# A change to a kernel

A Trainium2 kernel in raw Bass. Each change is traced through the code before it is run; then its result is given, and at the end why.

## The inputs

The reference program's inputs, by name, type and shape:

~~~text
x: float32 [16, 512, 512]
ctx_1024: float32 [16, 77, 512]
L0_xattn_pe: float32 [1024, 128]
L0_xattn_W_in: float32 [512, 512]
L0_xattn_b_in: float32 [512]
L0_xattn_g_ln: float32 [512]
L0_xattn_beta_ln: float32 [512]
L0_xattn_Wp1: float32 [128, 640]
L0_xattn_bp1: float32 [640]
L0_xattn_Wp2: float32 [640, 512]
L0_xattn_bp2: float32 [512]
L0_xattn_a: float32 [1]
L0_xattn_g1: float32 [512]
L0_xattn_be1: float32 [512]
L0_xattn_W1a: float32 [512, 1024]
L0_xattn_b1a: float32 [1024]
L0_xattn_W1b: float32 [1024, 512]
L0_xattn_b1b: float32 [512]
L0_xattn_g2: float32 [512]
L0_xattn_be2: float32 [512]
L0_xattn_W2a: float32 [512, 1024]
L0_xattn_b2a: float32 [1024]
L0_xattn_W2b: float32 [1024, 512]
L0_xattn_b2b: float32 [512]
L0_ffn_w_router: float32 [512]
L0_ffn_W1: float32 [512, 2048]
L0_ffn_b1: float32 [2048]
L0_ffn_W2: float32 [2048, 512]
L0_ffn_b2: float32 [512]
~~~

## The kernel

This version passes the check below. Parts that the changes do not touch are left out, as marked.

~~~python
import math
from collections import namedtuple
from contextlib import ExitStack
import concourse.bass as bass
from concourse import mybir
ALU = mybir.AluOpType
ACT = mybir.ActivationFunctionType
F32 = mybir.dt.float32
F32R = mybir.dt.float32r
I32 = mybir.dt.int32
U32 = mybir.dt.uint32
P = 128
EPS = 1e-5
D = 512
KC = D // P
NB, S = 16, 512
NT = S // P
F = 1024
NF = F // P
FM = 2048
NFM = FM // P
# ... lines 22 to 34 left out
GROWS = 2 * (EDGES[-1] + P) + PAD
DH = D // 2
ZPH = [len(range(ph, CTX, 2)) for ph in range(2)]
# ... lines 38 to 43 stand in the diff
class LayerNorm:
    def __init__(self, nc, sb, sem, name, const):
        self.nc, self.const = nc, const
# ... lines 47 to 56 left out
        self.shift = sb(name + "_shift", [P, NT])
# ... lines 58 to 66 left out
    def pool(self, pool, n, shift=False):
        pool.wait_ge(self.s_mv, NT * n + NT)
        self.nc.gpsimd.tensor_tensor(self.veps[:, :], self.mv[:, :, 1], self.const[:, 1, :],
                                     ALU.add).then_inc(self.s_veps, 1)
# ... lines 71 to 73 left out
        if shift:
# ... lines 75 to 78 left out
            self.nc.gpsimd.tensor_tensor(self.shift[:, :], self.const[:, 2, :], self.prod[:, :],
                                         ALU.subtract).then_inc(self.s_shift, 1)
class DoubleLayerNorm:
    def __init__(self, nc, sb, sem, name, const):
# ... lines 83 to 88 left out
        self.shift = sb(name + "_shift", [P, 2, NT])
# ... lines 90 to 103 left out
    def pool(self, pool, n):
        pool.wait_ge(self.s_mv, NT * n + NT)
        self.nc.gpsimd.tensor_tensor(self.veps[:, 0, :], self.mv[:, :, 1], self.const[:, 1, :], ALU.add)\
            .then_inc(self.s_veps, 1)
        self.nc.gpsimd.tensor_scalar(self.veps[:, 1, :], self.mv[:, :, 1], 1.0 + EPS, EPS * EPS, ALU.mult, ALU.add)\
# ... lines 109 to 117 left out
        for k in range(2):
            pool.wait_ge(self.s_prod, 2 * n + 1 + k)
            self.nc.gpsimd.tensor_tensor(self.shift[:, k, :], self.const[:, 2, :], self.prod[:, k, :],
# ... lines 121 to 123 left out
class Halves:
    def __init__(self, nc, sem, name, src, hi, lo, raw, scale=None, parts=1):
# ... lines 126 to 129 left out
        self.s_lo = sem(f"{name}_split")
# ... lines 131 to 138 left out
    def split_hi(self, act, k):
        self.loaded(act, k)
        scale = {} if self.scale is None else {"scale": self.scale[:, k:k + 1]}
        self.nc.scalar.activation(self.hi[:, k], self.raw[:, k], ACT.Copy, **scale).then_inc(self.s_hi, 1)
    def split_lo(self, dve, k, nth=None, on=None):
        dve.wait_ge(self.s_hi, (k if nth is None else nth) + 1)
        hi = self.hi[:, k].bitcast(F32)
        if self.scale is None:
            op = (on or self.nc.vector).tensor_tensor(self.lo[:, k], self.raw[:, k], hi, ALU.subtract)
        else:
            op = self.nc.vector.scalar_tensor_tensor(self.lo[:, k], self.raw[:, k], self.scale[:, k:k + 1],
                                                     hi, ALU.mult, ALU.subtract)
        op.then_inc(self.s_lo, 1)
def bias_chunk(pe, out, raw, beta, k):
    for h in range(2):
        last = pe.matmul(out[h][0:1, :], beta[:, k:k + 1], raw[:, h * 512:(h + 1) * 512],
                         start=(k == 0), stop=(k == KC - 1), skip_group_check=True)
# ... lines 156 to 158 left out
def product(pe, out, terms, last=True):
# ... lines 160 to 163 left out
class Room:
    def __init__(self, nc, at, end):
        self.nc, self.at, self.end = nc, at, end
    def take(self, name, shape, dt=F32, line=32):
        at = -(-self.at // line) * line
        self.at = at + math.prod(shape[1:]) * 4
        assert self.at <= self.end, (name, self.at, self.end)
        return self.nc.alloc_sbuf_tensor_at(name, shape, dt, offset=at)
def cut3(flat, at, k, n):
    return flat[:, at:at + k * n].rearrange("p (k n) -> p k n", k=k)
LINE = 256
# ... lines 175 to 191 left out
def setup(nc, T, weights, spectra, tables, fz, s_fz, b1, zhi, zlo, gpad, const, s_g2, X0, s_x0,
          b_cols, s_bcols, ln0, b_b1, s_b_b1, ident, s_id, s_const):
    with ExitStack() as ctx:
# ... lines 195 to 203 left out
        ct = [h[:, :, 0:ZROWS] for h in weights.halves(0, KC, ZPAD)]
        win = weights.halves(2 * KC * ZPAD, KC, D)
# ... lines 206 to 217 left out
        m_ct = Halves(nc, sem, "context", T["ctxT"], *ct, parts=KC)
# ... lines 219 to 222 left out
        m_w1 = Halves(nc, sem, "w1a", T["W1a"], *w1, scale=g1c, parts=2)
        m_w2 = Halves(nc, sem, "w1b", T["W1b"], *w2, parts=4)
# ... lines 225 to 227 left out
        s_w2a = [sem(f"w2a_loaded{k}") for k in range(KC)]
# ... lines 229 to 255 left out
        s_cols = sem("columns_loaded")
# ... lines 257 to 285 left out
        def _(sp):
            m_wp1.load(sp)
            m_pet.load(sp)
            sp.dma_start(ident, T["ident"]).then_inc(s_id, 16)
# ... lines 290 to 304 left out
            sp.dma_start(g1c[:, :], T["g1"]).then_inc(s_cols, 16)
            sp.dma_start(be1c[:, :], T["be1"]).then_inc(s_cols, 16)
            sp.dma_start(b1c[:, :], T["b1a"]).then_inc(s_cols, 16)
# ... lines 308 to 373 left out
        def _(act):
# ... lines 375 to 380 left out
            def hidden(n):
                f, m = HID[n]
                act.wait_ge(s_hid, n + 1)
                nc.scalar.activation(ps[n % R][:, :], ps[n % R][:, :], ACT.Silu,
                                     bias=bp1[:, f:f + 1]).then_inc(s_silu, 1)
# ... lines 386 to 430 left out
            act.wait_ge(s_cols, 48)
# ... lines 432 to 452 left out
        def _(dve):
# ... lines 454 to 487 left out
            def z_affine(n):
# ... lines 489 to 492 left out
                nc.vector.scalar_tensor_tensor(at, at, rstd[0:r, k:k + 1], vec["beta_ln"][0:r, :],
                                               ALU.mult, ALU.add).then_inc(s_n, 1)
# ... lines 495 to 537 left out
            def copy_bias(c, banks):
                dve.wait_ge(s_b, KC * c + KC)
# ... lines 540 to 544 left out
            for k in range(KC):
                dve.wait_ge(s_b, KC + k + 1)
# ... lines 547 to 550 left out
            nc.vector.tensor_tensor(b_b1[:, :], bps[0][:, 0:NF], b_cols[2][:, :], ALU.add).then_inc(s_b_b1, 1)
# ... lines 552 to 554 left out
            nc.vector.tensor_tensor(b1[:, :], zps[0][:, 0:NF], b1c[:, :], ALU.add).then_inc(s_bout, 1)
        @block.tensor
        def _(pe):
# ... lines 558 to 600 left out
            pe.wait_ge(m_wp1.s_lo, 1)
            pe.wait_ge(m_pet.s_lo, 1)
            for n in range(NH - 2):
                hidden(n)
            pe.wait_ge(m_wp2.s_lo, KH)
# ... lines 606 to 610 left out
            pe.wait_ge(m_win.s_lo, KC)
            pe.wait_ge(m_ct.s_lo, KC)
            pe.wait_ge(m_dft.s_lo, 1)
# ... lines 614 to 627 left out
            pe.wait_ge(s_cols, 48)
            for k in range(KC):
                m_w1.loaded(pe, k)
                bias_chunk(pe, zps, m_w1.raw[:, k], be1c, k).then_inc(s_b, 1)
            bias_to_column(0, bps[0])
            bias_to_column(1, zps[0])
class FfnRoom:
    def __init__(self, nc, ctx, sem, room):
# ... lines 636 to 648 left out
        self.s_t = sem("transposed")
        self.s_thi = sem("transposed_hi_done")
        self.s_xT = sem("input_ready")
class Ffn:
    def __init__(self, nc, room, nf, func, w1, w2, b1, units_before, tiles_before, turned_before=0):
        self.turned_before = turned_before
        self.nc, self.nf, self.func, self.w1, self.w2, self.b1 = nc, nf, func, w1, w2, b1
        self.xT, self.hid, self.acc, self.up, self.side = room.xT, room.hid, room.acc, room.up, room.side
        self.s_up, self.s_act, self.s_hi, self.s_hid, self.s_down = room.s_up, room.s_act, room.s_hi, room.s_hid, room.s_down
        self.s_acc, self.s_sum, self.s_hat, self.s_t, self.s_thi, self.s_xT = \
# ... lines 659 to 666 left out
    def turned(self, u):
        return NT * (self.turned_before + u)
# ... lines 669 to 706 left out
    def transpose(self, pe, src, ident, t):
        for k in range(KC):
            last = pe.transpose(self.side[t % 2][:, k * P:(k + 1) * P], src[:, k * P:(k + 1) * P], ident)
        last.then_inc(self.s_t, 1)
    def activate(self, act, u, f):
        self.activate_up(act, u, f)
        self.hidden_hi(act, u, f)
    def activate_up(self, act, u, f):
        act.wait_ge(self.s_up, self.tiles(u) + f + 1)
        self.nc.scalar.activation(self.up[f % 2][:, :], self.up[f % 2][:, :], self.func,
                                  bias=self.b1[:, f:f + 1]).then_inc(self.s_act, 1)
# ... lines 718 to 722 left out
    def input_hi(self, act, u, t):
        act.wait_ge(self.s_t, self.turned(u) + t + 1)
        side = self.side[t % 2][:, :].rearrange("p (k n) -> p k n", k=KC)
        self.nc.scalar.activation(self.xT[0][:, :, t * P:(t + 1) * P], side, ACT.Copy).then_inc(self.s_thi, 1)
    def hidden_lo(self, dve, u, f):
        dve.wait_ge(self.s_hi, self.tiles(u) + f + 1)
        self.nc.vector.tensor_tensor(self.hid[1][:, f % 2, :], self.up[f % 2][:, :],
                                     self.hid[0][:, f % 2, :].bitcast(F32), ALU.subtract)\
            .then_inc(self.s_hid, 1)
# ... lines 732 to 742 left out
class Turned:
    def __init__(self, nc, sem, name, ffn, src, blocks, moved):
        self.nc, self.ffn, self.src, self.blocks, self.moved = nc, ffn, src, blocks, moved
# ... lines 746 to 756 left out
    def move(self, sp):
        blocks = self.blocks.rearrange("p (k j n) -> p k j n", k=KC, j=4)
        for i in range(NT):
            for j in range(4):
                sp.dma_start(self.moved[32 * j:32 * j + 32, :, i * P:(i + 1) * P],
                             blocks[32 * i:32 * i + 32, :, j, :]).then_inc(self.s_moved, 16)
    def input_hi(self, act, k):
        self.nc.scalar.activation(self.ffn.xT[0][:, k, :], self.moved[:, k, :], ACT.Copy).then_inc(self.ffn.s_thi, 1)
    def input_lo(self, dve, u, k):
        dve.wait_ge(self.ffn.s_thi, self.ffn.rows(u) + k + 1)
        self.nc.vector.tensor_tensor(self.ffn.xT[1][:, k, :], self.moved[:, k, :], self.ffn.xT[0][:, k, :].bitcast(F32),
# ... lines 768 to 770 left out
    for par in range(2):
        body(par, 0, par, par == 0, False)
    with eng.Fori(1, n - 1) as i:
        for par in range(2):
            body(2 * i + par, i, par, False, False)
    for par in range(2):
# ... lines 777 to 779 left out
def ffn_weights(weights):
    return weights.halves(0, KC, F), weights.halves(2 * KC * F, NF, D)
def stage_a_tables(tables):
    return tables.halves(0, 1, 4 * P)
def stage_a(nc, sem, room, T, weights, spectra, tables, fz, s_fz, ffn, hat, s_g2, X0, s_x0, X1, s_ys, zhi, zlo, y_dram,
            ident, next_w1, s_y0, ln0, next_ln):
    inv = stage_a_tables(tables)
    G = filter_spectra(spectra)
    X = [X0, X1]
    SLOTS = 4
    pr = [room.take(f"a_pr{h}", [P, SLOTS, D], F32R, LINE) for h in "hl"]
    zn = room.take("a_zn", [P, 2, D], F32R, LINE)
    b2 = room.take("a_b2", [P, D])
    zs = room.take("a_zs", [P, 4, D])
    ta = [room.take(f"a_ta{n}", [P, D]) for n in range(2)]
    tb = [room.take(f"a_tb{n}", [P, D]) for n in range(2)]
    conv = room.take("a_conv", [P, 2, D])
# ... lines 797 to 799 left out
    s_x = [[sem(f"x_loaded{p}_{h}") for h in range(2)] for p in range(2)]
# ... lines 801 to 811 left out
    s_r = sem("ffn_output_done")
# ... lines 813 to 820 left out
    def sync(sp):
# ... lines 822 to 828 left out
        def store_y(b, par, h):
            sp.dma_start(one(y_rows, b, h), X[par][:, half[h], :]).then_inc(s_ys[par], 16)
        def load_x(b, i, par, first, h):
            if not first:
                sp.wait_ge(s_ys[1 - par], 32 * (i + par) - 16 + 16 * h)
            sp.dma_start(X[1 - par][:, half[h], :], one(x_rows, b + 1, h)).then_inc(s_x[1 - par][h], 16)
        def body(b, i, par, first, last):
# ... lines 836 to 844 left out
            if last:
                sp.wait_ge(s_ys[0], 32 * (NB // 2))
                sp.dma_start(X[0][:, :, :], y_dram.rearrange("b (t p) d -> b p t d", p=P)[0]).then_inc(s_y0, 16)
                sp.wait_ge(s_pc, STEPS * NP * b + STEPS * 3 + MULT_AT[3])
                next_w1.load(sp)
# ... lines 850 to 853 left out
    def rest_sync(sp):
        for h in range(2):
            sp.wait_ge(s_y, NT * (NB - 1) + 2 * h + 2)
            sp.dma_start(one(y_rows, NB - 1, h), X[1][:, half[h], :]).then_inc(s_ys[1], 16)
    def gpsimd(pool):
        def add_bias(n, par):
            for t in range(NT):
                pool.wait_ge(s_xn, NT * n + t + 1)
                nc.gpsimd.tensor_tensor(X[par][:, t, :], X[par][:, t, :], b2[:, :], ALU.add).then_inc(s_xb, 1)
        pool.wait_ge(s_vec, 16)
        add_bias(0, 0)
        def body(b, i, par, first, last):
            if last:
                next_ln.pool(pool, 0, shift=True)
            else:
                ln0.pool(pool, b + 1)
                add_bias(b + 1, 1 - par)
        batches_loop(pool, body)
    def scalar(act):
        def next_hat_tile(t):
# ... lines 874 to 876 left out
            if t >= 2:
                act.wait_ge(ffn.s_t, NT * NB + t - 1)
            nc.scalar.activation(hat[:, t % 2, :], X[0][:, t, :], ACT.Identity, bias=next_ln.shift[:, t:t + 1],
                                 scale=next_ln.rstd[:, t:t + 1]).then_inc(s_hat, 1)
        def hat_tile(n, par, t):
            if t == 0:
                act.wait_ge(ln0.s_shift, 2 * n + 2)
            if t >= 2:
                act.wait_ge(ffn.s_t, NT * n + t - 1)
            nc.scalar.activation(hat[:, t % 2, :], X[par][:, t, :], ACT.Identity, bias=ln0.shift[:, 1, t:t + 1],
                                 scale=ln0.rstd[:, 1, t:t + 1]).then_inc(s_hat, 1)
        def normalise(n, par, t):
            nc.scalar.activation(X[par][:, t, :], X[par][:, t, :], ACT.Identity, bias=ln0.shift[:, 0, t:t + 1],
                                 scale=ln0.rstd[:, 0, t:t + 1]).then_inc(s_xn, 1)
        def z_copy(b, n, first=False):
# ... lines 892 to 907 left out
        hat_tile(0, 0, 0)
        hat_tile(0, 0, 1)
        ffn.input_hi(act, 0, 0)
        ffn.input_hi(act, 0, 1)
        hat_tile(0, 0, 2)
        hat_tile(0, 0, 3)
# ... lines 914 to 919 left out
        def body(b, i, par, first, last):
            for f in range(NF):
                ffn.activate_up(act, b, f)
# ... lines 923 to 928 stand in the diff
                    z_copy(b, 3, first)
                if f in (2, 3, 4, 6):
                    product_hi(b, par, (2, 3, 4, 6).index(f), first)
                if f == 6 and last:
                    next_hat_tile(0)
                    next_hat_tile(1)
                if f == 6 and not last:
# ... lines 936 to 949 stand in the diff
                product_hi(b, par, 4, first)
# ... lines 951 to 957 stand in the diff
                z_copy(b + 1, 0)
                z_copy(b + 1, 1)
            product_hi(b, par, 5, first)
# ... lines 961 to 968 left out
    def output(dve, b, par, t):
        dve.wait_ge(s_xb, NT * b + t + 1)
        ffn.output_summed(dve, b, t)
        nc.vector.tensor_tensor(X[par][:, t, :], ffn.acc[t][:, :], X[par][:, t, :], ALU.add).then_inc(s_r, 1)
    def y(dve, b, par, t):
# ... lines 974 to 979 left out
        nc.vector.tensor_tensor(X[par][:, t, :], by, X[par][:, t, :], ALU.mult).then_inc(s_y, 1)
    def outputs(dve, b, par):
        for t in range(NT):
            output(dve, b, par, t)
        dve.wait_ge(s_r, NT * b + NT)
# ... lines 985 to 988 left out
    def vector(dve):
        def part(b, par, k, first):
# ... lines 991 to 1001 left out
            def add(term):
                nc.vector.tensor_tensor(acc, acc, term, ALU.add).then_inc(s_pc, 1)
# ... lines 1004 to 1010 left out
            if j == 1:
# ... lines 1012 to 1015 left out
                add(t0)
                if p >= 1:
                    product_lo(dve, b, par, p - 1)
            if j == 2:
                dve.wait_ge(s_pc, done + 4)
                multiply(3, t0)
                add(t1)
            if j == 3:
                dve.wait_ge(s_pc, done + 6)
                add(t0)
# ... lines 1026 to 1028 left out
        def body(b, i, par, first, last):
            for f in range(NF):
                ffn.hidden_lo(dve, b, f)
                if f == 1 and not first:
                    y(dve, b - 1, 1 - par, 2)
# ... lines 1034 to 1045 stand in the diff
                    dve.wait_ge(s_y0, 16)
                    next_ln.dve(dve, X[0], 0)
                if f in (3, 4) and not last:
# ... lines 1049 to 1054 stand in the diff
                outputs(dve, b, par)
        batches_loop(dve, body)
    def rest_outputs(dve):
# ... lines 1058 to 1069 left out
    def tensor(pe):
# ... lines 1071 to 1080 left out
        def transpose(n, t):
            pe.wait_ge(s_hat, NT * n + t + 1)
            ffn.transpose(pe, hat[:, t % 2, :], ident, t)
# ... lines 1084 to 1089 left out
        def body(b, i, par, first, last):
            for f in range(NF):
# ... lines 1092 to 1110 left out
            ffn.down_product(pe, b, NF - 2)
# ... lines 1112 to 1114 left out
            ffn.down_product(pe, b, NF - 1)
# ... lines 1116 to 1121 left out
    return Stage(sync, gpsimd, scalar, vector, tensor), (rest_sync, rest_outputs, rest_y, rest_inverse), (s_pc, STEPS * NP * NB, s_y)
class Ranking:
    def __init__(self, nc, large, sb, sem, scratch, const, ident):
        self.nc, self.ident = nc, ident
        self.x1, self.us = (large(n, [P, NT, D]) for n in ("x1", "u"))
# ... lines 1127 to 1131 left out
        self.sc, self.rk = sb("scores", [P, NT]), sb("ranks", [P, NT])
# ... lines 1133 to 1140 left out
        self.s_x1 = sem("x1_done")
# ... lines 1142 to 1154 left out
    def normalise(self, act, n, first=False):
# ... lines 1156 to 1158 left out
        for t in range(NT):
            self.nc.scalar.activation(self.xm[:, t, :], self.x1[:, t, :], ACT.Identity,
                                      bias=self.ln.shift[:, t:t + 1], scale=self.ln.rstd[:, t:t + 1])\
                .then_inc(self.s_xm, 1)
    def x1_stats(self, dve, n):
        dve.wait_ge(self.s_x1, NT * n + NT)
        self.ln.dve(dve, self.x1, n)
    def scores(self, dve, n, tiles):
        for t in tiles:
            dve.wait_ge(self.s_xm, NT * n + t + 1)
            self.nc.vector.tensor_tensor_reduce(self.junk, self.xm[:, t, :], self.wr, 1.0, 0.0, ALU.mult, ALU.add,
# ... lines 1170 to 1173 left out
    def count(self, dve, n, t, spread):
        if t == 0:
            dve.wait_ge(self.s_st, n + 1)
        self.nc.vector.tensor_scalar(self.junk, spread, self.sc[:, t:t + 1], None, ALU.is_gt, ALU.add,
# ... lines 1178 to 1184 left out
    def ranks(self, dve, n):
        v, at = self.nc.vector, bass.ds(n * NT, NT)
        v.tensor_tensor(self.rk[:, :], self.cnt[:, 0, :], self.cnt[:, 1, :], ALU.add).then_inc(self.s_rk, 1)
        dve.wait_ge(self.s_rk, n + 1)
        v.tensor_tensor(self.row[:, :], self.rk[:, :], self.base[:, at], ALU.add).then_inc(self.s_row, 1)
# ... lines 1190 to 1192 left out
    def post(self, pool, n, first=False):
        if not first:
            pool.wait_ge(self.s_us, 16 * n)
        for t in range(NT):
            pool.wait_ge(self.s_xm, NT * n + t + 1)
            self.nc.gpsimd.tensor_tensor(self.us[:, t, :], self.x1[:, t, :], self.xm[:, t, :], ALU.add)\
# ... lines 1199 to 1204 left out
    def scatter(self, pool, n, xs_dram):
# ... lines 1206 to 1208 left out
        for t in range(NT):
            pool.indirect_dma_start(xs_dram[:, :], bass.IndirectOffsetOnAxis(ap=self.row[:, t:t + 1], axis=0),
                                    self.rec[:, t, :], None).then_inc(self.s_sct, 16)
    def spread_scores(self, pe, n, side):
        pe.wait_ge(self.s_scb, NT * n + NT)
        for t in range(NT):
            last = pe.transpose(side[:, t * P:(t + 1) * P], self.scb[:, t, :], self.ident)
        last.then_inc(self.s_st, 1)
def stage_b(nc, sem, X, T, m_w1, m_w2, ffn, next_ffn, b1, s_b1, s_cols, next_w1, Y, s_ys, s_y0, s_sel,
            y_dram, out, xs_dram, ident, ln0, hat, rk, rest, a_done, Yt, hats, blocks, moved):
# ... lines 1219 to 1221 left out
    sel = Y[0]
    td = Turned(nc, sem, "next", ffn, Yt, blocks, moved)
# ... lines 1224 to 1226 left out
    s_x = sem("x_loaded")
    s_hat = ffn.s_hat
    s_yb = sem("y_bias_added")
    s_r = sem("ffn_output_done")
# ... lines 1231 to 1236 left out
    def sync(sp):
        sp.wait_ge(ffn.s_up, ffn.tiles(0))
        m_w2.load(sp)
# ... lines 1240 to 1243 left out
        sp.dma_start(Y[1][:, :, :], one(y_dram, 1)).then_inc(s_yl[1], 16)
# ... lines 1245 to 1248 left out
        def body(b, i, par, first, last):
            if not first:
                sp.wait_ge(rk.s_x1, NT * b)
            sp.dma_start(X[:, :, :], one(T["x"], b)).then_inc(s_x, 16)
# ... lines 1253 to 1255 left out
            elif not last:
                sp.wait_ge(s_r, NT * b)
                sp.dma_start(Y[1 - par][:, :, :], one(y_dram, b + 1)).then_inc(s_yl[1 - par], 16)
# ... lines 1259 to 1263 left out
            else:
                sp.wait_ge(s_r, NT * b)
                sp.wait_ge(rk.s_sct, 16 * NT * 2)
                load_routed(sp, xs_dram, sel, 0, s_sel)
                sp.wait_ge(ffn.s_xT, ffn.rows(b) + NT)
                next_w1.load(sp)
# ... lines 1270 to 1273 left out
    def gpsimd(pool):
        def add_bias(n, i, par, early):
            for t in range(NT):
# ... lines 1277 to 1280 left out
                nc.gpsimd.tensor_tensor(Y[par][:, t, :], Y[par][:, t, :], b2, ALU.add).then_inc(s_yb, 1)
        pool.wait_ge(s_vec, 16)
        add_bias(0, 0, 0, True)
        def body(b, i, par, first, last):
            if not first:
                rk.ln.pool(pool, b - 1, shift=True)
            if first:
                ln0.pool(pool, 1, shift=True)
            else:
                rk.post(pool, b - 1, isinstance(b, int) and b == 1)
            if first:
                add_bias(1, 0, 1, True)
                pool.wait_ge(s_hat, ffn.rows(1) + NT)
                ln0.pool(pool, 2, shift=True)
            elif not last:
                if not isinstance(b, int) or b < NB - 2:
                    pool.wait_ge(s_scaled, NT * b)
                    ln0.pool(pool, b + 2, shift=True)
                add_bias(b + 1, i + par, 1 - par, False)
                pool.wait_ge(ffn.s_xT, ffn.rows(b + 1) + NT)
            if not first:
                rk.scatter(pool, b - 1, xs_dram)
        batches_loop(pool, body)
    def scalar(act):
        def hat_tile(n, par, t):
# ... lines 1306 to 1314 stand in the diff
                act.wait_ge(ln0.s_shift, n + 1)
                if not isinstance(n, int) or n > 2:
                    act.wait_ge(td.s_blocks, NT * (n - 2))
            nc.scalar.activation(hats[:, t, :], Yt[:, t, :], ACT.Identity, bias=ln0.shift[:, t:t + 1],
                                 scale=ln0.rstd[:, t:t + 1]).then_inc(s_scaled, 1)
        def body(b, i, par, first, last):
            beside = not first and not last
            for f in range(NF):
                if first and f == 0:
                    act.wait_ge(s_b1, 1)
                ffn.activate(act, b, f)
                if first:
                    m_w2.split_hi(act, f)
# ... lines 1328 to 1334 stand in the diff
            if beside:
                act.wait_ge(ffn.s_up, ffn.tiles(b) + NF)
                act.wait_ge(td.s_moved, 16 * 4 * NT * b)
                for k in range(KC):
                    td.input_hi(act, k)
                return
            turned = ffn if first else next_ffn
            u = 1 if first else 0
            turned.input_hi(act, u, 0)
# ... lines 1344 to 1355 stand in the diff
            if t == 0 and not first:
# ... lines 1357 to 1367 stand in the diff
                ffn.hidden_lo(dve, b, f)
                if beside and f in (1, 2):
                    for t in (2 * f - 2, 2 * f - 1):
                        dve.wait_ge(s_scaled, NT * (b - 1) + t + 1)
                        if not (isinstance(b, int) and b == 1):
# ... lines 1373 to 1381 stand in the diff
                        nc.vector.memset(rk.ones, 1.0).then_inc(s_one, 1)
                        dve.wait_ge(s_one, 1)
                        dve.wait_ge(s_rv, 64)
# ... lines 1385 to 1391 stand in the diff
                        rk.scores(dve, b - 1, (0, 1, 2))
                    if f == 4:
                        rk.scores(dve, b - 1, (3,))
# ... lines 1395 to 1399 left out
                if first and f == 4:
                    dve.wait_ge(s_yl[1], 16)
                    ln0.dve(dve, Y[1], 1)
                if f == (7 if first else 4) and (not isinstance(b, int) or b < NB - 2):
                    dve.wait_ge(ln0.s_shift, b + 2)
                    dve.wait_ge(td.s_loaded, 16 * NT * (b + 1))
                    ln0.dve(dve, Yt, b + 2)
            for t in range(NT):
# ... lines 1408 to 1411 left out
                if last and t == 1:
                    next_w1.split_lo(dve, 0)
            for t in range(NT):
                output(b, par, t, first)
# ... lines 1416 to 1427 stand in the diff
            ffn.transpose(pe, sel[:, t, :], ident, t)
        pe.wait_ge(m_w1.s_lo, KC)
        def body(b, i, par, first, last):
            for f in range(NF):
# ... lines 1432 to 1434 left out
                if f >= 2:
                    if first:
                        pe.wait_ge(m_w2.s_lo, f - 1)
# ... lines 1438 to 1443 left out
            if first or last:
                if first:
                    pe.wait_ge(a_y, NT * NB)
                else:
                    pe.wait_ge(rk.s_cnt, 2 * NT * b)
# ... lines 1449 to 1469 stand in the diff
    meta = small.take("c_meta", [P, NB, 2, 2])
    weight = small.take("c_weight", [P, NR])
# ... lines 1472 to 1477 stand in the diff
    s_bw = sem("weighted_bias_done")
    s_u = sem("update_done")
    s_go = sem("update_scatter_started")
# ... lines 1481 to 1484 left out
    td = Turned(nc, sem, "next", ffn, sel, blocks, moved)
    def load_rows(sp, q):
        r = xs_dram.rearrange("(q e r) w -> q e r w", e=2, q=NPAIR)[:, :, 0:TOP, 0:D].rearrange(
# ... lines 1488 to 1495 left out
    def sync(sp):
        sp.dma_start(b1[:, :], T["b1"]).then_inc(s_vec, 16)
        sp.dma_start(b2, bcast(T["b2"])).then_inc(s_vec, 16)
        sp.wait_ge(ffn.s_down, ffn.tiles(0) + 2)
        m_w2.load(sp)
        def body(q, first, last):
            if first:
                sp.wait_ge(ffn.s_t, ffn.turned(0) + NT)
                load_routed(sp, xs_dram, sel, 1, s_sel)
# ... lines 1505 to 1509 left out
            if first:
# ... lines 1511 to 1513 left out
                marks = xs_dram.rearrange("(b r) w -> b r w", b=NB)[:, 0:TOP, D:D + 2].rearrange("b (h p) w -> h p b w", p=P)
# ... lines 1515 to 1517 left out
                sp.wait_ge(ffn.s_t, ffn.turned(1) + NT)
# ... lines 1519 to 1522 left out
    def gpsimd(pool):
        rk.ln.pool(pool, NB - 1, shift=True)
        rk.post(pool, NB - 1)
        rk.scatter(pool, NB - 1, xs_dram)
        pool.wait_ge(rk.s_us, 16 * NB)
        def body(q, first, last):
            pool.wait_ge(s_ix, 2 * q + 2)
            for t in range(NT):
                pool.wait_ge(s_u, NT * q + t + 1)
                pool.sem_inc(s_go, 1)
                pool.indirect_dma_start(out_rows, bass.IndirectOffsetOnAxis(ap=tokb[:, t:t + 1], axis=0),
                                        upd[:, t, :], None, compute_op=ALU.add).then_inc(s_os, 16)
# ... lines 1535 to 1551 stand in the diff
                    if f == 14:
                        act.wait_ge(s_meta, 32)
                        nc.scalar.activation(weight[:, :], meta[:, :, :, 0], ACT.Sigmoid).then_inc(s_wt, 1)
# ... lines 1555 to 1559 left out
            elif not last:
                act.wait_ge(ffn.s_up, ffn.tiles(q) + NFM)
                act.wait_ge(td.s_moved, 16 * 4 * NT * q)
                for k in range(KC):
                    td.input_hi(act, k)
        loop(act, body)
    def vector(dve):
# ... lines 1567 to 1576 left out
            nc.vector.tensor_copy(tokb[:, :], tok[:, at]).then_inc(s_ix, 1)
            nc.vector.tensor_copy(wtb[:, :], weight[:, at]).then_inc(s_ix, 1)
        def body(q, first, last):
# ... lines 1580 to 1588 stand in the diff
                        dve.wait_ge(td.s_moved, 16 * 4 * NT * (q - 1))
# ... lines 1590 to 1596 stand in the diff
                        rk.scores(dve, NB - 1, (2 * f - 14, 2 * f - 13))
                    if f in (10, 11):
                        rk.count(dve, NB - 1, 2 * f - 20, ffn.side[0][:, :])
# ... lines 1600 to 1612 left out
            for t in range(NT):
                dve.wait_ge(s_bw, NT * q + t + 1)
                ffn.output_summed(dve, q, t)
                nc.vector.scalar_tensor_tensor(upd[:, t, :], ffn.acc[t][:, :], wtb[:, t:t + 1], upd[:, t, :],
                                               ALU.mult, ALU.add).then_inc(s_u, 1)
# ... lines 1618 to 1620 left out
    def tensor(pe):
        def transpose(n, t):
            if t == 0:
                pe.wait_ge(s_sel, 32 * n + 32)
            ffn.transpose(pe, sel[:, t, :], ident, t)
        def body(q, first, last):
            for f in range(NFM):
                if first and f % 4 == 0:
                    pe.wait_ge(m_w1.s_lo, f // 4 + 1)
# ... lines 1630 to 1633 left out
                if f >= 2:
                    if first:
                        pe.wait_ge(m_w2.s_lo, f - 1)
# ... lines 1637 to 1639 left out
            if last:
                ffn.down_last_two(pe, q)
                return
# ... lines 1643 to 1654 stand in the diff
def program(nc, T, out):
    gpad = nc.dram_tensor("gpad", [GROWS, D], F32, kind="Internal").ap()
    zhi = nc.dram_tensor("zhi", [ZROWS, D], F32, kind="Internal").ap()
    zlo = nc.dram_tensor("zlo", [ZROWS, D], F32, kind="Internal").ap()
    y_dram = nc.dram_tensor("y_mid", [NB, S, D], F32, kind="Internal").ap()
    xs_dram = nc.dram_tensor("rows_by_rank", [NB * S, RW], F32, kind="Internal").ap()
    with ExitStack() as ctx:
        def sb(n, shape, dt=F32):
            return ctx.enter_context(nc.sbuf_tensor(n, shape, dt))
        ident = sb("ident", [P, P])
# ... lines 1665 to 1667 left out
        half = 2 * KC * F
        weights = Place(nc, ctx, "weights", 2 * half)
        spectra = Place(nc, ctx, "spectra", 2 * 2 * NP * D)
        b_cols = [sb(f"b_{n}", [P, w]) for n, w in (("g2", KC), ("be2", KC), ("b2a", NF))]
        b_b1, s_b_b1 = sb("b_b1", [P, NF]), sem("b_bias_done")
        s_cols = sem("b_columns_loaded")
        top = nc.sbuf_top
        X = [nc.alloc_sbuf_tensor_at(f"tokens{p}", [P, NT, D], F32, offset=top - (p + 1) * NT * D * 4)
# ... lines 1676 to 1678 left out
        s_y0, s_sel = sem("first_y_loaded"), sem("routed_rows_loaded")
        b_w1 = Halves(nc, sem, "w2a", T["W2a"], *spectra.halves(0, KC, F), scale=b_cols[0])
        by_columns = [cut3(t, at, KC, FM).rearrange("p k (c n) -> p c k n", c=4)
                      for t, at in ((spectra.split, 0), (weights.split, half), (weights.raw, half))]
        c_w1 = Halves(nc, sem, "w1", T["W1"].rearrange("(k p) (c n) -> p c k n", p=P, c=4), *by_columns, parts=4)
        ln0 = DoubleLayerNorm(nc, sb, sem, "ln0", const)
        b_ln0 = LayerNorm(nc, sb, sem, "bln0", const)
        b1 = sb("a_b1", [P, NF])
# ... lines 1687 to 1690 left out
        setup(nc, T, weights, spectra, tables, fz, s_fz, b1, zhi, zlo, gpad, const, s_g2, X[0], s_x0,
              b_cols, s_cols, ln0, b_b1, s_b_b1, ident[:, :], s_id, s_const)
        with ExitStack() as main:
            main.enter_context(nc.cleanup_on_exit())
            def msem(n):
                return nc.alloc_semaphore(name=n)
            upper = top - NT * D * 4
            room = Room(nc, after_tables, upper)
            shared = FfnRoom(nc, main, msem, room)
            a_room = Room(nc, room.at, upper - NT * D * 4)
            b_room = Room(nc, room.at, upper)
            small = Room(nc, tables.at, after_tables)
            a_ffn = Ffn(nc, shared, NF, ACT.Silu, *(w[:2] for w in ffn_weights(weights)), b1, 0, 0)
            b_w2 = Halves(nc, msem, "w2b", T["W2b"], *weights.halves(0, NF, D), parts=4)
            b_ffn = Ffn(nc, shared, NF, ACT.Silu, (b_w1.hi, b_w1.lo), (b_w2.hi, b_w2.lo), b_b1, NB, NF * NB, NB)
            rk = Ranking(nc, lambda n, shape: b_room.take(f"rk_{n}", shape),
                         lambda n, shape, dt=F32: small.take(f"rk_{n}", shape, dt), lambda n: msem(f"rk_{n}"),
                         spectra.raw[:, KC * FM:], const, ident[:, :])
            w2h_at = (upper - NFM * D * 4) // LINE * LINE
            assert b_room.at <= w2h_at
            c_w2 = Halves(nc, msem, "w2", T["W2"],
                          Room(nc, w2h_at, upper).take("c_w2h", [P, NFM, D], F32R), cut3(weights.split, 0, NFM, D),
                          cut3(weights.raw, 0, NFM, D), parts=8)
            c_b1 = small.take("c_b1", [P, NFM])
# ... lines 1715 to 1731 stand in the diff
            def _(sp):
                a.sync(sp)
                b.sync(sp)
# ... lines 1735 to 1755 left out
_INS = {'x': 'x', 'ctx_1024': 'ctxT', 'L0_xattn_pe': 'peT', 'L0_xattn_W_in': 'W_in', 'L0_xattn_b_in': 'b_in',
# ... lines 1757 to 1761 left out
        'L0_ffn_W1': 'W1', 'L0_ffn_b1': 'b1', 'L0_ffn_W2': 'W2', 'L0_ffn_b2': 'b2'}
_COLUMNS = ("bp1", "g1", "be1", "b1a", "g2", "be2", "b2a", "b1")
def _constants(np):
# ... lines 1765 to 1787 left out
    c["ident"] = np.eye(P)
# ... lines 1789 to 1793 left out
def kernel(**inputs):
# ... lines 1795 to 1799 left out
    arrays, T = {}, {}
# ... lines 1801 to 1811 left out
    for full, a in arrays.items():
        T[full[3:]] = nc.dram_tensor(full, a.shape, _mybir.dt.from_np(a.dtype), kind="ExternalInput").ap()
# ... lines 1814 to 1817 left out
~~~

## The check

Each version is built for the chip and then run in the instruction-level simulator with its race detector on. The run must end, and the outputs must be finite and agree with the reference within bounds. A version can fail by a data race, a semaphore race, a deadlock, NaN or inf, wrong values, a read of memory that it has not written, or a refusal by the build. The simulator fills memory that was never written with NaN and refuses most reads of bytes that still belong to an earlier tile.

## Change 1, to the kernel above

~~~diff
--- before.py
+++ after.py
@@ -38,6 +38,7 @@
 RW = D + 2
 HALF = 64
 RP = 6
+X_UNDER = 6
 ZPAD = -(-ZROWS // 64) * 64
 Stage = namedtuple("Stage", "sync gpsimd scalar vector tensor")
 CONSTANTS = (-0.5, EPS, 0.0)
@@ -923,6 +924,9 @@
                 if f == 7:
                     conv_copy(b, 0, first)
                     conv_copy(b, 1, first)
+                    if last:
+                        next_w1.split_hi(act, 0)
+                        next_w1.split_hi(act, 1)
                 ffn.hidden_hi(act, b, f)
                 if f == 0:
                     z_copy(b, 2, first)
@@ -936,14 +940,12 @@
                     for t in (0, 1):
                         hat_tile(b + 1, 1 - par, t)
                         normalise(b + 1, 1 - par, t)
-            if last:
-                next_w1.split_hi(act, 0)
             ffn.input_hi(act, b + 1, 0)
             ffn.input_hi(act, b + 1, 1)
             if last:
                 next_hat_tile(2)
                 next_hat_tile(3)
-                next_w1.split_hi(act, 1)
+                next_w1.split_hi(act, 2)
             else:
                 hat_tile(b + 1, 1 - par, 2)
                 hat_tile(b + 1, 1 - par, 3)
@@ -951,7 +953,6 @@
             ffn.input_hi(act, b + 1, 2)
             ffn.input_hi(act, b + 1, 3)
             if last:
-                next_w1.split_hi(act, 2)
                 next_w1.split_hi(act, 3)
                 product_hi(b, par, 4, first)
             else:
@@ -1034,12 +1035,11 @@
                     y(dve, b - 1, 1 - par, 3)
                 if f == 7:
                     if last:
-                        next_w1.split_lo(dve, 0)
+                        next_w1.split_lo(dve, 2)
                     ffn.input_lo(dve, b + 1, 2)
                     ffn.input_lo(dve, b + 1, 3)
                     if last:
-                        for k in range(1, KC):
-                            next_w1.split_lo(dve, k)
+                        next_w1.split_lo(dve, 3)
                 for k in range(3 * f, 3 * f + 3):
                     part(b, par, k, first)
                 if f == 4 and last:
@@ -1049,6 +1049,9 @@
                     dve.wait_ge(s_x[1 - par][f - 3], 16 * (i + 1))
                     ln0.dve(dve, X[1 - par], b + 1, (2 * f - 6, 2 * f - 5))
                 if f == 6:
+                    if last:
+                        next_w1.split_lo(dve, 0)
+                        next_w1.split_lo(dve, 1)
                     ffn.input_lo(dve, b + 1, 0)
                     ffn.input_lo(dve, b + 1, 1)
             if not last:
@@ -1306,9 +1309,7 @@
             if t == 0:
                 act.wait_ge(ln0.s_shift, n + 1)
                 act.wait_ge(s_yl[par], 16)
-            if t >= 2:
-                act.wait_ge(ffn.s_t, ffn.turned(n) + t - 1)
-            nc.scalar.activation(hat[:, t % 2, :], Y[par][:, t, :], ACT.Identity, bias=ln0.shift[:, t:t + 1],
+            nc.scalar.activation(hats[:, t, :], Y[par][:, t, :], ACT.Identity, bias=ln0.shift[:, t:t + 1],
                                  scale=ln0.rstd[:, t:t + 1]).then_inc(s_hat, 1)
         def scale(n, t):
             if t == 0:
@@ -1328,7 +1329,8 @@
                 if f == 2 and not first:
                     rk.normalise(act, b - 1, isinstance(b, int) and b == 1)
                 if first and f in (6, 7):
-                    hat_tile(1, 1, f - 6)
+                    hat_tile(1, 1, 2 * f - 12)
+                    hat_tile(1, 1, 2 * f - 11)
                 if beside and f in (0, 1):
                     scale(b + 1, 2 * f)
                     scale(b + 1, 2 * f + 1)
@@ -1344,12 +1346,16 @@
             turned.input_hi(act, u, 1)
             if last:
                 next_w1.split_hi(act, 0)
-            else:
-                hat_tile(1, 1, 2)
-                hat_tile(1, 1, 3)
             turned.input_hi(act, u, 2)
             turned.input_hi(act, u, 3)
         batches_loop(act, body)
+    def residual(dve, n):
+        dve.wait_ge(s_x, 16 * n + 16)
+        dve.wait_ge(s_r, NT * n + NT)
+        for t in range(NT):
+            nc.vector.tensor_tensor(rk.x1[:, t, :], rk.x1[:, t, :], X[:, t, :], ALU.add).then_inc(rk.s_x1, 1)
+    def rest_residual(dve):
+        residual(dve, NB - 1)
     def vector(dve):
         def output(b, par, t, first):
             dve.wait_ge(s_yb, NT * b + t + 1)
@@ -1357,11 +1363,6 @@
                 dve.wait_ge(rk.s_u, NT * b)
             ffn.output_summed(dve, b, t)
             nc.vector.tensor_tensor(rk.x1[:, t, :], ffn.acc[t][:, :], Y[par][:, t, :], ALU.add).then_inc(s_r, 1)
-        def residual(n):
-            dve.wait_ge(s_x, 16 * n + 16)
-            dve.wait_ge(s_r, NT * n + NT)
-            for t in range(NT):
-                nc.vector.tensor_tensor(rk.x1[:, t, :], rk.x1[:, t, :], X[:, t, :], ALU.add).then_inc(rk.s_x1, 1)
         def body(b, i, par, first, last):
             beside = not first and not last
             for f in range(NF):
@@ -1373,9 +1374,9 @@
                             dve.wait_ge(td.s_moved, 16 * 4 * NT * (b - 1))
                         td.blocks_turn(dve, hats[:, t, :], t)
                 if first:
+                    m_w2.split_lo(dve, f)
                     if f == 0:
                         rest_outputs(dve)
-                    m_w2.split_lo(dve, f)
                     if f == 2:
                         rest_y(dve)
                     if f == 6:
@@ -1385,7 +1386,7 @@
                         rk.token_numbers(dve)
                 if not first:
                     if f == 0:
-                        residual(b - 1)
+                        residual(dve, b - 1)
                     if f == 1:
                         rk.x1_stats(dve, b - 1)
                     if f == 3:
@@ -1416,12 +1417,10 @@
             dve.wait_ge(s_r, NT * b + NT)
             dve.sem_inc(ffn.s_acc, 1)
         batches_loop(dve, body)
-        residual(NB - 1)
-        dve.wait_ge(rk.s_x1, NT * NB)
     def tensor(pe):
         def transpose(n, t):
             pe.wait_ge(s_hat, ffn.rows(n) + t + 1)
-            ffn.transpose(pe, hat[:, t % 2, :], ident, t)
+            ffn.transpose(pe, hats[:, t, :], ident, t)
         def transpose_routed(t):
             if t == 0:
                 pe.wait_ge(s_sel, 32)
@@ -1449,21 +1448,23 @@
                 for t in (0, 1):
                     transpose_routed(t) if last else transpose(b + 1, t)
             if first:
-                pe.wait_ge(m_w2.s_lo, NF)
+                pe.wait_ge(m_w2.s_lo, NF - 1)
             ffn.down_product(pe, b, NF - 2)
             if first or last:
                 for t in (2, 3):
                     pe.wait_ge(ffn.s_xT, ffn.rows(b) + NT + t - 1)
                     transpose_routed(t) if last else transpose(b + 1, t)
+            if first:
+                pe.wait_ge(m_w2.s_lo, NF)
             ffn.down_product(pe, b, NF - 1)
         batches_loop(pe, body)
-    return Stage(sync, gpsimd, scalar, vector, tensor)
+    return Stage(sync, gpsimd, scalar, vector, tensor), rest_residual
 def load_routed(sp, xs_dram, sel, q, s_sel):
     rows = xs_dram.rearrange("(b r) d -> b r d", b=NB)[:, 0:TOP, 0:D].rearrange("(q e) (h p) d -> q p e h d", e=2, p=P)
     for e in range(2):
         src = rows[bass.ds(q, 1), :, e].rearrange("o p h d -> (o p) h d")
         sp.dma_start(sel[:, 2 * e:2 * e + 2, :], src).then_inc(s_sel, 16)
-def stage_c(nc, sem, small, T, m_w1, m_w2, ffn, b1, sel, s_sel, xs_dram, out, ident, rk, blocks, moved):
+def stage_c(nc, sem, small, rest_residual, T, m_w1, m_w2, ffn, b1, sel, s_sel, xs_dram, out, ident, rk, blocks, moved):
     upd = rk.x1
     b2 = rk.b2[1]
     NR = NB * TOP // P
@@ -1472,6 +1473,7 @@
     tok = small.take("c_tok", [P, NR], U32)
     tokb = small.take("c_tokb", [P, NT], U32)
     wtb = small.take("c_wtb", [P, NT])
+    warm = small.take("c_warm", [P, 1])[:, :]
     NPAIR = NB // 2
     s_vec, s_meta = sem("vectors_loaded"), sem("scores_and_tokens_loaded")
     s_wt, s_tok, s_ix = sem("weights_done"), sem("tokens_done"), sem("tokens_and_weights_picked")
@@ -1535,17 +1537,19 @@
         loop(pool, body)
     def scalar(act):
         act.wait_ge(s_vec, 32)
-        act.wait_ge(rk.s_x1, NT * NB)
+        nc.scalar.activation(warm, b1[:, 0:1], ffn.func)
         def weighted_bias(q):
             act.wait_ge(s_ix, 2 * q + 2)
             for t in range(NT):
                 nc.scalar.activation(upd[:, t, :], b2, ACT.Copy, scale=wtb[:, t:t + 1]).then_inc(s_bw, 1)
         def body(q, first, last):
             for f in range(NFM):
+                ffn.activate(act, q, f)
                 if first and f + 1 < m_w1.K:
                     m_w1.split_hi(act, f + 1)
-                ffn.activate(act, q, f)
                 if first:
+                    if f == X_UNDER:
+                        act.wait_ge(rk.s_x1, NT * NB)
                     m_w2.split_hi(act, f)
                     if f == 6:
                         rk.normalise(act, NB - 1)
@@ -1580,9 +1584,12 @@
             for f in range(NFM):
                 if f == 6 and not first:
                     pick(q, False)
+                ffn.hidden_lo(dve, q, f)
+                if first and f == 0:
+                    m_w2.split_lo(dve, 0)
+                    rest_residual(dve)
                 if first and f + 1 < m_w1.K:
                     m_w1.split_lo(dve, f + 1)
-                ffn.hidden_lo(dve, q, f)
                 if not first and not last and f == 3:
                     dve.wait_ge(td.s_loaded, 16 * NT * q)
                     if not isinstance(q, int) or q > 1:
@@ -1590,7 +1597,8 @@
                     for t in range(NT):
                         td.blocks_turn(dve, sel[:, t, :], t)
                 if first:
-                    m_w2.split_lo(dve, f)
+                    if f > 0:
+                        m_w2.split_lo(dve, f)
                     if f == 4:
                         rk.x1_stats(dve, NB - 1)
                     if f in (7, 8):
@@ -1643,12 +1651,13 @@
             if first:
                 transpose(q + 1, 0)
                 transpose(q + 1, 1)
-                pe.wait_ge(m_w2.s_lo, NFM)
+                pe.wait_ge(m_w2.s_lo, NFM - 1)
             ffn.down_product(pe, q, NFM - 2)
             if first:
                 for t in (2, 3):
                     pe.wait_ge(ffn.s_xT, ffn.rows(q) + NT + t - 1)
                     transpose(q + 1, t)
+                pe.wait_ge(m_w2.s_lo, NFM)
             ffn.down_product(pe, q, NFM - 1)
         loop(pe, body)
     return Stage(sync, gpsimd, scalar, vector, tensor)
@@ -1715,17 +1724,17 @@
             c_ffn = Ffn(nc, shared, NFM, ACT.Gelu_apprx_tanh,
                         (cut3(spectra.split, 0, KC, FM), cut3(weights.split, KC * FM, KC, FM)),
                         (c_w2.hi, c_w2.lo), c_b1, 2 * NB, 2 * NF * NB, NB + 2)
-            b_x = Room(nc, w2h_at, upper).take("b_x", [P, NT, D])
+            b_x = Room(nc, w2h_at + X_UNDER * D * 4, upper).take("b_x", [P, NT, D])
             hat = Room(nc, upper - NT * D * 4 - 2 * D * 4, upper).take("hat", [P, 2, D])
             a_room.end -= 2 * D * 4
             a, rest, a_done = stage_a(nc, lambda n: msem(f"a_{n}"), a_room, T, weights, spectra, tables, fz, s_fz, a_ffn, hat,
                                       s_g2, X[0], s_x0, X[1], s_ys, zhi, zlo, y_dram, ident[:, :], b_w1, s_y0, ln0, b_ln0)
             beside = [weights.raw[:, half + n * NT * D:half + (n + 1) * NT * D] for n in range(4)]
             beside = [beside[n] if n == 2 else cut3(beside[n], 0, NT, D) for n in range(4)]
-            b = stage_b(nc, lambda n: msem(f"b_{n}"), b_x, T, b_w1, b_w2, b_ffn, c_ffn, b_b1, s_b_b1, s_cols,
+            b, rest_residual = stage_b(nc, lambda n: msem(f"b_{n}"), b_x, T, b_w1, b_w2, b_ffn, c_ffn, b_b1, s_b_b1, s_cols,
                         c_w1, X, s_ys, s_y0, s_sel, y_dram, out, xs_dram, ident[:, :], b_ln0, hat, rk, rest, a_done, *beside)
             c_moved = cut3(rk.rec[:, :, :].rearrange("p t w -> p (t w)"), 0, KC, NT * P)
-            c = stage_c(nc, lambda n: msem(f"c_{n}"), small, T, c_w1, c_w2, c_ffn, c_b1, X[0], s_sel, xs_dram, out,
+            c = stage_c(nc, lambda n: msem(f"c_{n}"), small, rest_residual, T, c_w1, c_w2, c_ffn, c_b1, X[0], s_sel, xs_dram, out,
                         ident[:, :], rk, rk.us[:, :, :].rearrange("p t d -> p (t d)"), c_moved)
             block = main.enter_context(nc.Block())
             @block.sync
~~~

### Trace

1. The hunks, in order.
 - `X_UNDER = 6` is new.
 - Stage a, last batch: `next_w1.split_hi` 0 and 1 move to `f == 7` before `hidden_hi`, 2 follows `next_hat_tile(3)`, 3 stays last. On Vector, lo 0 and 1 move to the end of `f == 6`, and lo 2 and 3 surround `input_lo` 2 and 3.
 - Stage b: `hat_tile` writes `hats[:, t, :]` without the `s_t` wait, all four tiles at f 6 and 7, and transposes read `hats`. `m_w2.split_lo(0)` now precedes `rest_outputs`. `residual(NB - 1)` moves to stage c, and the closing Vector wait goes.
 - Both PE tails wait for one fewer `s_lo`, then for the last.
 - Stage c: new `warm`, the `s_x1` wait moves to f 6, and split and activate swap order.
 - `b_x` moves up by 6 rows.

2. Stage a, ACT against Vector. Does Vector's `split_lo(0)` at the end of f 6 close a cycle? It needs `s_hi >= 1`, posted by ACT at f 7 after `activate_up(7)` and two `conv_copy` calls. The old Vector waited at that same point in `input_lo(b + 1, 0)` for `input_hi`, which ACT issues after all of f 7. The new wait is met earlier than one already needed there. The load comes from SP after `s_pc` and `s_y0` work that precedes this point. No cycle.

3. The later splits. Vector f 7 waits `s_hi >= 3`. ACT posts it after `next_hat_tile(2)` and `(3)`, which need `s_t` at 65 and 66, the transposes of tiles 0 and 1. Their `input_hi` calls are already issued, and nothing there needs Vector's f 7. Vector then runs `input_lo` 2 and 3, and lo 3 waits for hi 3, which ACT issues after `input_hi(3)`. The order on both sides agrees: hi 0,1,2,3 and lo 0,1,2,3, so the absolute counts 1..4 hold.

4. Do early hi writes strike spectra still being multiplied? `b_w1` lies in `spectra.halves(0, KC, F)`. The place is sized by 12288 elements, 2048 per part p, which suggests p 0..3 fill 0..8191; the helper's lines are left out. SP loads only after `s_pc >= ... STEPS * 3 + MULT_AT[3]`, and `split_hi` begins with `loaded`, so ACT inherits that order. The old Vector already ran every lo, and waited for every hi, before parts 21..23, so those parts cannot read the region on the passing schedule. The new lo 0 and 1 come after parts 18..20 in Vector order, and hi is guarded by the load. Closed.

5. `hats` is `weights.raw[half + 2048 : half + 4096]`, elements 10240..12287. Who used it last? Stage a's second FFN matrix starts at 8192, so PE reads it until the last stage a down product. ACT reaches `hat_tile` at f 6 of stage b's batch 0 after waiting for `s_up` of that batch, posted by PE after those products. The Trainium skill states that matmuls complete in program order. Closed.

6. The removed `s_t` wait protected a two-slot buffer. Four slots now serve tiles 0..3 once. The next writer is `scale(2, t)` in batch 1, whose blocks wait is skipped for n = 2. Is a transpose still reading? At the end of batch 0 ACT runs `input_hi(1, 0..3)`, each waiting `s_t >= turned + t + 1`, so all four transposes are done. Vector's blocks turn waits for `s_scaled`. Closed.

7. `hat_tile` inputs: `ln0.s_shift >= 2` needs statistics at Vector f 4, and `s_yl[1]` needs the y store after `rest_y` at f 2. ACT waits at f 6, after issuing activation 6, so Vector can get through f 6. Pool overwrites rstd and shift for n = 2 only after `s_hat >= rows(1) + NT`, all four tiles.

8. `m_w2.split_lo(0)` before `rest_outputs`: `hidden_lo(0)` ahead of it already requires ACT's `activate(0)`. ACT next issues `m_w2.split_hi(0)`. SP's first lines are the `s_up >= tiles(0)` wait and `m_w2.load`, ahead of the left-out lines, needing no y. No loop.

9. PE waits: `down_product(NF - 2)` uses row 6, needing `s_lo` 7 = NF - 1, and row 7 needs 8. In stage c, rows 14 and 15 need 15 and 16. The counts are right, and the intervening transposes wait only for inputs.

10. The `b_x` address. `w2h_at` is at or below upper - 32768. `b_x` starts 12288 bytes higher and takes 8192, ending at `w2h_at + 20480`, at or below upper - 12288, where `hat` starts. It covers `c_w2.hi` rows 6..9 exactly. Rows 0..5 hold nothing of `b_room` because of `assert b_room.at <= w2h_at`.

11. Does SP's first load of `b_x` strike stage a data, such as `a_conv`? The `Y[1]` load precedes it. `Y[1]` is stage a's `X[1]`, whose final store waits for all `s_y`, so conv, products and biases are consumed. The exact wait before the `Y[1]` load is left out, but the load cannot be right ahead of that store.

12. ACT's moved `s_x1` wait. Before f 6 it writes rows 0..5 only. At f 6 it waits `rk.s_x1 >= NT * NB`, then writes row 6. Rows 6..9 are free after the residual; rows 12..15 are `Y[1]`, read by outputs counted in `s_r`, which the residual waited for. What else did the early wait cover? `m_w1.split_hi(1)` overwrites b's first matrix in spectra; it now follows `activate(q, 0)`, whose `s_up` comes from PE after all b products. Closed.

13. Vector in c: `hidden_lo(0)`, `m_w2.split_lo(0)`, residual, `m_w1.split_lo(1)`. ACT: activate 0, `m_w1.split_hi(1)`, `m_w2.split_hi(0)`. SP's m_w2 load waits for `s_down`, and no SP wait printed ahead of it needs the last residual. PE f 2 needs lo 1, and f 4 needs `m_w1.s_lo` 2; both arrive. Residual waits `s_x` 256 and `s_r` 64, already produced. `x1_stats` at f 4 has its own `s_x1` wait, replacing the removed one.

14. `warm` is a [P, 1] write from `b1` after `s_vec >= 32`, so the source is loaded. Nobody reads it, and its table bytes were last used in stage b's first batch. It costs at most 32 bytes of `small`, whose total cannot be formed.

15. The riskiest access is ACT's `c_w2.hi` write over `b_x`; the `f == X_UNDER` wait closes it. The `hats` rewrite is closed by the `input_hi` waits. Remaining doubt is in left-out lines and the size of `small`. The forecast is a pass.

Verdict before the run: it passes the check (chance of passing: 82 in 100).

### Result

The version passed the check. It also gave the right result on a Trainium2 chip.

## Why change 1 passed

A near version read memory that it had not written, or went out of bounds:

~~~text
RuntimeError: Attempt to read data for sbuf tensor b_x_1198 (id: 89) accessed memory that's potentially conflicting with
  - c_w2h_1196 (line 171, 
~~~

From that version to this one:

~~~diff
--- before.py
+++ after.py
@@ -39,4 +39,5 @@
 HALF = 64
 RP = 6
+X_UNDER = 6
 ZPAD = -(-ZROWS // 64) * 64
 Stage = namedtuple("Stage", "sync gpsimd scalar vector tensor")
@@ -1548,4 +1549,6 @@
                     m_w1.split_hi(act, f + 1)
                 if first:
+                    if f == X_UNDER:
+                        act.wait_ge(rk.s_x1, NT * NB)
                     m_w2.split_hi(act, f)
                     if f == 6:
@@ -1722,5 +1725,5 @@
                         (cut3(spectra.split, 0, KC, FM), cut3(weights.split, KC * FM, KC, FM)),
                         (c_w2.hi, c_w2.lo), c_b1, 2 * NB, 2 * NF * NB, NB + 2)
-            b_x = Room(nc, w2h_at, upper).take("b_x", [P, NT, D])
+            b_x = Room(nc, w2h_at + X_UNDER * D * 4, upper).take("b_x", [P, NT, D])
             hat = Room(nc, upper - NT * D * 4 - 2 * D * 4, upper).take("hat", [P, 2, D])
             a_room.end -= 2 * D * 4
~~~

The easiest place to break is the space that `b_x` shares with `c_w2.hi`. The change moves the last residual into stage c and removes ACT's opening `act.wait_ge(rk.s_x1, NT * NB)`. ACT can therefore write the first rows of `c_w2.hi` while batch 15 of `x` still lies in `b_x`.

Vector forces part of this. It issues `m_w2.split_lo(dve, 0)` before `rest_residual(dve)`, and that split waits for ACT's hi of row 0. Row 0 is thus always written before the residual reads `b_x`.

Two lines keep this right. `w2h_at + X_UNDER * D * 4` starts `b_x` 12288 bytes up, over rows 6 to 9. `if f == X_UNDER` puts the `rk.s_x1` wait at 64 before `m_w2.split_hi(act, 6)`, so only rows 0 to 5 are written early. The rule comes from the code and the near version's message: bytes still to be read may not be taken over.

The near version lacked both lines. There `b_x` began at `w2h_at`, over rows 0 to 3. Its message names a read of `b_x` that conflicts with `c_w2h`. The reading instruction is not named; it is likely the residual's `X[:, t, :]`. `b_x` still ends at `w2h_at + 20480`, at or below the start of `hat`.

The trace in hindsight. The forecast was right. Steps 10 and 12 decided it: they place `b_x` on rows 6 to 9 and show that the wait stands before row 6. Step 13 gives Vector's order but does not say that `split_lo(0)` forces row 0 to be written before the residual.

Step 9 is false in "the intervening transposes wait only for inputs": those of tiles 2 and 3 also stand behind `pe.wait_ge(ffn.s_xT, ...)`. The new `s_lo` waits ask for no more than the old ones did, so the finding stands.

Step 4 (the layout of the spectra), step 11 (the wait before the `Y[1]` load) and step 14 (the former users of the table bytes and the size of `small`) rested on left-out lines. The pass settles that `small` has room and that the checker found no fault there.

To carry over. When a read is moved past a stage boundary and an early wait is removed, check which rows of the overlapping buffer the next stage writes before the new wait, and that the old buffer starts above them.
